# Tanh recurrence, state-space convolution, gated scan and mixture-of-experts layer

A Trainium2 kernel in raw Bass, and a series of changes to it. Each change is traced through the code, then its result is given.

The tensor engine runs a 512-step tanh recurrence in PSUM banks 0 and 1. The vector engine transposes each step's sums and the scalar engine applies the tanh, while the sync engine streams input steps into the two halves of `xst`. The same loops build convolution kernels, which go through `k_pad` in DRAM and return as Toeplitz blocks. The convolution result is added into `xtok`, a gated scan runs over it, a shared expert is added, and sixteen routed experts are added through `slots_in` and `slots_out`. The five engine streams are written by hand, and counting semaphores order the streams: 16 per DMA, 1 per compute instruction that signals, compared with running totals computed from the loop index.

## The inputs

The reference program's inputs, by name, type and shape:

~~~text
x: float32 [8, 512, 256]
cond_1024: float32 [8, 256]
L0_cond_Wx: float32 [256, 256]
L0_cond_Wh: float32 [256, 256]
L0_cond_b: float32 [256]
L0_attn_A_log: float32 [64]
L0_attn_D: float32 [256]
L0_attn_C_re: float32 [256, 64]
L0_attn_C_im: float32 [256, 64]
L0_attn_log_dt: float32 [256]
L0_cond2_W_f: float32 [256, 256]
L0_cond2_b_f: float32 [256]
L0_cond2_W_i: float32 [256, 256]
L0_cond2_b_i: float32 [256]
L0_cond2_W_h: float32 [256, 256]
L0_cond2_b_h: float32 [256]
L0_ffn_router_w: float32 [256, 16]
L0_ffn_router_b: float32 [16]
L0_ffn_w_gate: float32 [16, 256, 352]
L0_ffn_w_up: float32 [16, 256, 352]
L0_ffn_w_down: float32 [16, 352, 256]
L0_ffn_sw_gate: float32 [256, 352]
L0_ffn_sw_up: float32 [256, 352]
L0_ffn_sw_down: float32 [352, 256]
~~~

## The kernel

This version passes the check below. Parts that the changes do not touch are left out, as marked.

~~~python
from contextlib import ExitStack
import concourse.bass as bass
from concourse import mybir
F32 = mybir.dt.float32
I32 = mybir.dt.int32
BF16 = mybir.dt.bfloat16
ACT = mybir.ActivationFunctionType
ALU = mybir.AluOpType
AX = mybir.AxisListType
P = 128
B, S, D = 8, 512, 256
C = D // P
TB = S // P
R = B * TB
Q = 32
J = P // Q
W = D // J
FILL = 256
G = 8
NST = 64
NH = NST // Q
NG = D // J
CG = 4
NCH = NG // CG
F = 352
FT = [(0, 128), (128, 128), (256, 96)]
NE, K = 16, 2
CAP = int(-(-1.25 * B * S * K // NE))
CT = CAP // P
HALF = CAP // 2
N = B * S
EPS = 1e-8
EARLY = 2
def build(nc, x_tok, x_steps, h0_rec, h0_gate, wx_d, wh_d, b_rec_d, a_bc_d, a_q_d, dt_bc_d, dt_q_d, c_q_d, d_k_d,
          gate_w, gate_b, router_w, router_b, sh_gate, sh_up, sh_down, ex_gate, ex_up, ex_down,
          ident_d, consts_d, iota_t_d, tri_d, resets_d, iota_e_d, out, stage):
    k_pad = nc.dram_tensor("k_pad", [D, 2 * P], F32).ap()
    slots_in = nc.dram_tensor("slots_in", [NE * CAP, D], F32).ap()
    slots_out = nc.dram_tensor("slots_out", [NE * CAP, D], F32).ap()
    with ExitStack() as ctx:
        def sb(name, shape, dt=F32):
            return ctx.enter_context(nc.sbuf_tensor(name, shape, dt))
        def sem(name):
            return ctx.enter_context(nc.semaphore(name))
        xtok = sb("xtok", [P, R, D])
        big = sb("big", [P, R * D])
        uT = big[:, :].rearrange("p (k t b) -> p k t b", k=C, b=B)
# ... lines 48 to 80 left out
        hring = sb("hring", [P, 2 * G, C, B])
        def part(at, shape):
            n = 1
            for s in shape:
                n *= s
            v = arena[:, at:at + n]
            if len(shape) == 2:
                return v.rearrange("p (a b) -> p a b", a=shape[0])
            if len(shape) == 3:
                return v.rearrange("p (a b c) -> p a b c", a=shape[0], b=shape[1])
            if len(shape) == 4:
                return v.rearrange("p (a b c d) -> p a b c d", a=shape[0], b=shape[1], c=shape[2])
            return v
# ... lines 94 to 122 left out
        NGB = 8
        gath = mid[:, 0:NGB * D].rearrange("p (z d) -> p z d", z=NGB)
        ps = ctx.enter_context(nc.psum_tensor("ps", [P, 8, 512], F32))
        names = """s_const s_x s_ps0 s_zero s_dtm s_dta s_lam s_kq s_kqe s_kc s_kmm s_kev s_sum s_zt s_h s_xdone s_hist
            s_utr s_uev s_ust s_pa s_pe s_qa s_qe s_tmm s_st s_xc s_qmm s_y s_ytr s_x1 s_c s_out
            s_x1tr s_x1ev s_gmm s_fic s_r s_ap s_ip s_new s_q s_w s_cs s_hid s_htr s_hev s_hadd s_lg s_lge s_ltr s_z s_e s_cnt s_rank s_idx
            s_sw s_smm s_ssil s_sact s_sdn s_sacc s_sc s_zf
            s_xtr s_xev s_emm s_esil s_eact s_edn s_eev s_comb""".split()
        sems = {n: sem(n) for n in names}
        (s_const, s_x, s_ps0, s_zero, s_dtm, s_dta, s_lam, s_kq, s_kqe, s_kc, s_kmm, s_kev, s_sum, s_zt, s_h, s_xdone, s_hist,
         s_utr, s_uev, s_ust, s_pa, s_pe, s_qa, s_qe, s_tmm, s_st, s_xc, s_qmm, s_y, s_ytr, s_x1, s_c, s_out,
         s_x1tr, s_x1ev, s_gmm, s_fic, s_r, s_ap, s_ip, s_new, s_q, s_w, s_cs, s_hid, s_htr, s_hev, s_hadd, s_lg, s_lge, s_ltr, s_z, s_e, s_cnt, s_rank, s_idx,
         s_sw, s_smm, s_ssil, s_sact, s_sdn, s_sacc, s_sc, s_zf,
         s_xtr, s_xev, s_emm, s_esil, s_eact, s_edn, s_eev, s_comb) = [sems[n] for n in names]
        s_xs = [sem("s_xs0"), sem("s_xs1")]
        s_kst = sem("s_kst")
        s_late = sem("s_late")
        s_t0 = [sem("s_t00"), sem("s_t01")]
        s_yst = [sem("s_yst0"), sem("s_yst1")]
# ... lines 142 to 145 left out
        loads = ((wx, wx_d), (brow, b_rec_d), (tri, tri_d), (wh, wh_d), (h0r, h0_rec), (a_q, a_q_d), (dt_q, dt_q_d), (a_bc, a_bc_d),
                 (dt_bc, dt_bc_d), (c_q, c_q_d), (d_k, d_k_d), (consts, consts_d), (iota_t, iota_t_d))
        late = ((ident, ident_d), (h0g, h0_gate), (gw, gate_w), (gb, gate_b), (rw, router_w), (rb, router_b),
                (resets, resets_d), (iota_e, iota_e_d))
        LOADED, LATE = 16 * len(loads), 16 * len(late)
        @block.sync
        def _(sp):
            for z in range(2):
                sp.dma_start(xst[:, z], x_steps[z]).then_inc(s_xs[z], 16)
            for dst, src in loads:
                sp.dma_start(dst[:], src).then_inc(s_const, 16)
            sp.wait_ge(s_zero, 1)
            sp.dma_start(k_pad[:, 0:P].rearrange("(c p) t -> p c t", p=P), zero[:, 0:C * P].rearrange("p (c t) -> p c t", c=C)).then_inc(s_kst, 16)
            for dst, src in late:
                sp.dma_start(dst[:], src).then_inc(s_late, 16)
            sp.dma_start(xtok[:], x_tok).then_inc(s_x, 16)
            sp.wait_ge(s_kst, 16)
            kv = k_pad[:, P:2 * P].rearrange("(c q j) t -> j c q t", c=J, j=CG)
            def ahead(i, z):
                sp.wait_ge(s_xdone, 2 * i + z + 1)
                sp.dma_start(xst[:, z], x_steps[bass.ds(2 * i + 2 + z, 1)].rearrange("o p k t b -> (o p) k t b")).then_inc(s_xs[z], 16)
            with sp.Fori(0, NCH) as i:
                for z in range(2):
                    ahead(i, z)
                sp.wait_ge(s_kev, i + 1)
                for j in range(CG):
                    sp.dma_start(kv[j, :, bass.ds(i, 1)].rearrange("c q t -> (c q) t"), ksb[Q * j:Q * j + J]).then_inc(s_kst, 16)
            with sp.Fori(NCH, S // G // 2 - 1) as i:
                for z in range(2):
                    ahead(i, z)
            for e in range(NE):
                sp.dma_start(slots_in[e * CAP:(e + 1) * CAP].rearrange("(p t) d -> p (t d)", p=P), zero[:]).then_inc(s_zf, 16)
            sp.wait_ge(s_kst, 16 + 16 * CG * NCH)
            kt = bass.AP(k_pad.tensor, 1, [[1, P], [2 * P * NG, J], [2 * P, NG], [1, P]])
            def toeplitz(z, chunk):
                for g in range(CG):
                    sp.dma_start(tp[:, z, g, :, 0:P], kt[:, :, bass.ds(chunk * CG + g, 1), :].rearrange("p j o t -> p j (o t)")).then_inc(s_t0[z], 16)
            for z in range(2):
                toeplitz(z, z)
            with sp.Fori(1, NCH // 2) as i:
                for z in range(2):
                    sp.wait_ge(s_tmm, 2 * i + z - 1)
                    toeplitz(z, 2 * i + z)
            if stage == 1:
                sp.wait_ge(s_x1, NCH)
                sp.dma_start(out, xtok[:]).then_inc(s_out, 16)
                sp.wait_ge(s_out, 16)
                return
            if stage == 2:
                sp.wait_ge(s_hid, 2 * B)
                sp.dma_start(out.rearrange("p r d -> p (r d)"), big[:]).then_inc(s_out, 16)
                sp.wait_ge(s_out, 16)
# ... lines 198 to 202 left out
            def weights(z, e):
                sp.dma_start(ewg[:, z], ex_gate[bass.ds(e, 1)].rearrange("o p c f -> (o p) c f")).then_inc(s_ew[z], 16)
                sp.dma_start(ewu[:, z], ex_up[bass.ds(e, 1)].rearrange("o p c f -> (o p) c f")).then_inc(s_ew[z], 16)
                sp.dma_start(ewd[:, z], ex_down[bass.ds(e, 1)].rearrange("o p c f -> (o p) c f")).then_inc(s_ew[z], 16)
            def inputs(z, e):
                sp.dma_start(xg[:, z], slots_in[bass.ds(e * CAP, CAP)].rearrange("(t p) d -> p t d", p=P)).then_inc(s_xg[z], 16)
            sp.wait_ge(s_idx, 1)
            for z in range(2):
# ... lines 211 to 214 left out
            def results(z, e):
                sp.dma_start(slots_out[bass.ds(e * CAP, CAP)].rearrange("(t p) d -> p t d", p=P), yo[:, z]).then_inc(s_yst[z], 16)
            with sp.Fori(0, NE // 2 - 1) as i:
                for z in range(2):
# ... lines 219 to 227 left out
            for r in range(R):
                sp.wait_ge(s_comb, 2 * r + 2)
                sp.dma_start(out[:, r], xtok[:, r]).then_inc(s_out, 16)
            sp.wait_ge(s_out, 16 * R)
        @block.gpsimd
        def _(pool):
            pool.memset(zero[:], 0.0).then_inc(s_zero, 1)
            def decay_args(z, chunk, done):
                d = dta_q[:, bass.ds(CG * chunk, CG), :].rearrange("p g h -> p (g h)")
                pool.tensor_tensor(qx[:, z], d.unsqueeze(2).to_broadcast([P, CG * NH, P]), iota_t[:].unsqueeze(1).to_broadcast([P, CG * NH, P]), ALU.mult).then_inc(done, 1)
            def power_args(z, chunk):
                pool.tensor_tensor(tp[:, z, :, :, P:P + NST].rearrange("p g j n -> p (g j) n"), dt_bc[:, bass.ds(CG * chunk, CG), :].rearrange("p g j -> p (g j)").unsqueeze(2).to_broadcast([P, CG * J, NST]),
                                   a_bc[:].unsqueeze(1).to_broadcast([P, CG * J, NST]), ALU.mult).then_inc(s_pa, 1)
            pool.wait_ge(s_const, LOADED)
            pool.wait_ge(s_dta, 1)
            decay_args(0, 0, s_kq)
# ... lines 244 to 253 left out
            def conv_args(s, z):
                pool.wait_ge(s_zero, 1)
                pool.wait_ge(s_tmm, s + 1)
                power_args(z, s + 2)
                pool.wait_ge(s_zero, 1)
                pool.wait_ge(s_qmm, 2 * s + 2)
                decay_args(z, s + 2, s_qa)
# ... lines 261 to 263 left out
            if stage == 1:
                return
            def gate_products(n, b, z, first):
                v = lambda m: gbuf[:, z, m]
                pool.wait_ge(s_zero, 1)
# ... lines 269 to 281 left out
            def hidden_sum(n, b, z):
                pool.wait_ge(s_zero, 1)
                pool.wait_ge(s_cs, n + 1)
                pool.tensor_tensor(hidT[:, z, bass.ds(TB * b, TB), :].rearrange("p r t -> p (r t)"), gbuf[:, z, 7], gbuf[:, z, 6], ALU.add).then_inc(s_hid, 1)
            for z in range(2):
                gate_products(z, 0, z, z == 0)
# ... lines 288 to 293 left out
            for n in range(2 * B):
                b, c = n // 2, n % 2
                pool.wait_ge(s_hev, n + 1)
                pool.tensor_tensor(xtok[:, 4 * b:4 * b + 4, c * P:(c + 1) * P], xtok[:, 4 * b:4 * b + 4, c * P:(c + 1) * P],
                                   hid_tok[:, 4 * b:4 * b + 4, c * P:(c + 1) * P], ALU.add).then_inc(s_hadd, 1)
            for b in range(EARLY):
                for f, (f0, fw) in enumerate(FT):
                    nf = 3 * b + f
                    pool.wait_ge(s_ssil, nf + 1)
                    if b >= 1:
                        pool.wait_ge(s_sdn, b)
                    pool.tensor_tensor(sact3[0:fw, f], ssil[0:fw, nf % 2], sup[0:fw, nf % 2], ALU.mult).then_inc(s_sact, 1)
            pool.wait_ge(s_zf, 16 * NE)
            pool.wait_ge(s_idx, 1)
            for r in range(R):
                for k in range(K):
                    pool.indirect_dma_start(out=slots_in[:, :], out_offset=bass.IndirectOffsetOnAxis(ap=idx[:, k, r:r + 1], axis=0),
                                            in_=hid_tok[:, r, :], in_offset=None, bounds_check=NE * CAP - 1, oob_is_err=False).then_inc(s_sc, 16)
            for z in range(2):
                pool.wait_ge(s_yst[z], 8 * NE)
            for n in range(K * R):
                r, k = n // 2, n % 2
                if n >= NGB:
                    pool.wait_ge(s_comb, n - NGB + 1)
                pool.indirect_dma_start(out=gath[:, n % NGB], out_offset=None, in_=slots_out[:, :],
                                        in_offset=bass.IndirectOffsetOnAxis(ap=idx[:, 2 + k, r:r + 1], axis=0)).then_inc(s_g[n % NGB], 16)
        @block.tensor
        def _(pe):
            pe.wait_ge(s_const, LOADED)
            pe.wait_ge(s_ps0, 1)
            pe.wait_ge(s_zero, 1)
            zero16 = zero[:].bitcast(BF16)
            def keep_up(columns):
                nc.tensor.matmul(ps[:, 6, 0:columns], zero16[:, 0:P], zero16[:, 0:columns], start=True, stop=True)
            def kernel_sums():
                for h in range(NH):
                    for j in range(CG):
                        last = nc.tensor.matmul(ps[Q * j:Q * j + J, 2, 0:P], cblk[:, j, h], qx[:, 0, NH * j + h], start=h == 0, stop=h == NH - 1, tile_position=(0, Q * j))
                last.then_inc(s_kmm, 1)
            def xpart(bank, t):
                for k in range(C):
                    for j in range(J):
                        nc.tensor.matmul(ps[Q * j:Q * j + B, bank, t * W:(t + 1) * W], xst[:, bank, k, t], wx[:, k, j * W:(j + 1) * W],
                                         start=t == 0 and k == 0, stop=False, skip_group_check=True, tile_position=(0, Q * j))
                for j in range(J):
                    last = nc.tensor.matmul(ps[Q * j:Q * j + B, bank, t * W:(t + 1) * W], tri[0:1, 1, 0:B], brow[:, j * W:(j + 1) * W],
                                            start=False, stop=False, skip_group_check=True, tile_position=(0, Q * j))
                return last
            pe.wait_ge(s_xs[0], 16)
            for t in range(G):
                last = xpart(0, t)
            last.then_inc(s_xdone, 1)
            def steps(i, bank, more, kernel):
                for t in range(G):
                    n = bank * G + t
                    pe.wait_ge(s_h, 2 * G * i + n + 1)
                    for k in range(C):
                        for j in range(J):
                            last = nc.tensor.matmul(ps[Q * j:Q * j + B, bank, t * W:(t + 1) * W], hring[:, (n - 1) % (2 * G), k], wh[:, k, j * W:(j + 1) * W],
                                                    start=False, stop=True, skip_group_check=True, tile_position=(0, Q * j))
                    last.then_inc(s_sum, 1)
                    if more:
                        if t == 0:
                            pe.wait_ge(s_xs[1 - bank], 16 * i + 16 + 16 * bank)
                        last = xpart(1 - bank, t)
                        if t == G - 1:
                            last.then_inc(s_xdone, 1)
                    if kernel and n == 11:
                        pe.wait_ge(s_ps0, 1)
                        pe.wait_ge(s_kqe, i + 1)
                        pe.wait_ge(s_kc, i + 1)
                        kernel_sums()
                    keep_up(FILL)
            IT = S // G // 2
            with pe.Fori(0, NCH) as i:
                for bank in range(2):
                    steps(i, bank, True, True)
            with pe.Fori(NCH, IT - 1) as i:
                for bank in range(2):
                    steps(i, bank, True, False)
            for bank in range(2):
                steps(IT - 1, bank, bank == 0, False)
            pe.wait_ge(s_hist, 2 * IT)
            pe.wait_ge(s_late, LATE)
            n = 0
            for tb in range(TB):
# ... lines 380 to 387 left out
            def own_block(s, z, wait):
# ... lines 389 to 391 left out
                for g in range(CG):
                    if wait and g % 2 == 0:
                        pe.wait_ge(s_y, 2 * s - 3 + g // 2)
                    o = (g % 2) * (P + NST)
# ... lines 396 to 415 left out
            def by_time(s, z, wait):
                pe.wait_ge(s_y, 2 * s + 2)
                if wait:
                    pe.wait_ge(s_x1, s - 1)
                for g in range(CG):
                    last = nc.tensor.transpose(ps[:, 4 + z, g * P:(g + 1) * P], ysb[:, z, g], ident[:])
                last.then_inc(s_ytr, 1)
                for _ in range(2):
                    keep_up(512)
# ... lines 425 to 442 left out
            def x1_turned(b):
                for c in range(C):
                    if b >= 3:
                        pe.wait_ge(s_hev, 2 * (b - 3) + c + 1)
                    elif b >= 1:
                        pe.wait_ge(s_x1ev, 2 * (b - 1) + c + 1)
                    for tb in range(TB):
                        last = nc.tensor.transpose(ps[:, 6 + c, tb * P:(tb + 1) * P], xtok[:, 4 * b + tb, c * P:(c + 1) * P], ident[:])
                    last.then_inc(s_x1tr, 1)
            def hid_turned(b):
                pe.wait_ge(s_hid, 2 * b + 2)
                for c in range(C):
                    pe.wait_ge(s_x1ev, min(2 * (b + 2) + c + 1, 2 * B))
                    if b >= B - 2:
                        pe.wait_ge(s_hev, 2 * (b - 1) + c + 1)
                    for tb in range(TB):
                        last = nc.tensor.transpose(ps[:, 6 + c, tb * P:(tb + 1) * P], hidT[:, c, 4 * b + tb, :], ident[:])
                    last.then_inc(s_htr, 1)
# ... lines 461 to 486 left out
            for q in range(2):
                for tb in range(TB):
                    last = nc.tensor.transpose(ps[:, 6 + q, tb * P:(tb + 1) * P], lgT[:, q, tb * P:(tb + 1) * P], ident[:])
            last.then_inc(s_ltr, 1)
            pe.wait_ge(s_sw, 48)
            nf = 0
            for b in range(B):
                for f, (f0, fw) in enumerate(FT):
                    if nf >= 2:
                        pe.wait_ge(s_sact, nf - 1)
                    for h, w in enumerate((swg, swu)):
                        for c in range(C):
                            last = nc.tensor.matmul(ps[0:fw, 2 * h + nf % 2, :], w[:, c, f0:f0 + fw], hidT[:, c, 4 * b:4 * b + 4, :].rearrange("p r t -> p (r t)"), start=c == 0, stop=c == C - 1)
                    last.then_inc(s_smm, 1)
                    nf += 1
                pe.wait_ge(s_sact, nf)
                if b >= 1:
                    pe.wait_ge(s_sacc, b)
                for tb in range(TB):
                    for f, (f0, fw) in enumerate(FT):
                        last = nc.tensor.matmul(ps[:, 4 + tb // 2, (tb % 2) * D:(tb % 2 + 1) * D], sact3[0:fw, f, tb * P:(tb + 1) * P], swd[0:fw, f], start=f == 0, stop=f == 2)
                last.then_inc(s_sdn, 1)
                if b == 0:
                    pe.wait_ge(s_cnt, 1)
                    for h in range(2):
                        last = nc.tensor.matmul(ps[:, 6 + h, :], tri[:, h], rt[:, 9], start=True, stop=True)
                    last.then_inc(s_rank, 1)
            def expert(i, z, first):
                pe.wait_ge(s_xg[z], 16 * i + 16)
                units = [[(0, t, t) for t in range(4)], [(1, t, t) for t in range(4)], [(0, 4, 0), (1, 4, 1)]]
                for u, tiles in enumerate(units):
                    if not (first and u < 2):
                        pe.wait_ge(s_xev, 6 * i + 3 * z + u - 1)
                    for c, t, at in tiles:
                        last = nc.tensor.transpose(ps[:, 6 + (z + u) % 2, at * P:(at + 1) * P], xg[:, z, t, c * P:(c + 1) * P], ident[:])
                    last.then_inc(s_xtr, 1)
                pe.wait_ge(s_xev, 6 * i + 3 * z + 3)
                pe.wait_ge(s_ew[z], 48 * i + 48)
                for m in range(6):
                    hf, f = m // 3, m % 3
                    f0, fw = FT[f]
                    if not (first and m < 2):
                        pe.wait_ge(s_eact, 12 * i + 6 * z + m - 1)
                    for h, w in enumerate((ewg, ewu)):
                        for c in range(C):
                            last = nc.tensor.matmul(ps[0:fw, 2 * h + m % 2, 0:HALF], w[:, z, c, f0:f0 + fw], xgT[:, c, hf * HALF:(hf + 1) * HALF], start=c == 0, stop=c == C - 1)
                    last.then_inc(s_emm, 1)
                pe.wait_ge(s_eact, 12 * i + 6 * z + 6)
                for t in range(CT):
                    if not (first and t < 2):
                        pe.wait_ge(s_eev, 10 * i + 5 * z + t - 1)
                    for f, (f0, fw) in enumerate(FT):
                        last = nc.tensor.matmul(ps[:, 4 + (z + t) % 2, 0:D], eact[0:fw, f, t * P:(t + 1) * P], ewd[0:fw, z, f], start=f == 0, stop=f == 2)
                    last.then_inc(s_edn, 1)
            expert(0, 0, True)
            expert(0, 1, False)
            with pe.Fori(1, NE // 2) as i:
                for z in range(2):
                    expert(i, z, False)
        @block.scalar
        def _(act):
            act.preload_act_table(ACT.Tanh)
            act.wait_ge(s_const, LOADED)
            nc.scalar.activation(a_bc[:], a_bc[:], ACT.Exp).then_inc(s_dtm, 1)
            nc.scalar.activation(a_q[:], a_q[:], ACT.Exp).then_inc(s_dtm, 1)
            nc.scalar.activation(dt_bc[:], dt_bc[:], ACT.Exp).then_inc(s_dtm, 1)
            nc.scalar.activation(dt_q[:], dt_q[:], ACT.Exp).then_inc(s_dtm, 1)
            act.wait_ge(s_dta, 1)
            nc.scalar.activation(lam[:], dta_q[:], ACT.Exp, scale=-float(P)).then_inc(s_lam, 1)
            def steps(i, kernel):
                for n in range(2 * G):
                    act.wait_ge(s_zt, 2 * G * i + n + 1)
                    nc.scalar.activation(hring[:, n], zt[:, n % 2].rearrange("p (k q) -> p k q", k=C)[:, :, 0:B], ACT.Tanh).then_inc(s_h, 1)
                    if kernel and 2 <= n < 2 + CG * NH:
                        if n == 2:
                            act.wait_ge(s_kq, i + 1)
                        last = nc.scalar.activation(qx[:, 0, n - 2], qx[:, 0, n - 2], ACT.Exp, scale=-1.0)
                        if n == 1 + CG * NH:
                            last.then_inc(s_kqe, 1)
            with act.Fori(0, NCH) as i:
                steps(i, True)
            with act.Fori(NCH, S // G // 2) as i:
                steps(i, False)
            def powers(s, z):
                act.wait_ge(s_pa, s + 1)
                nc.scalar.activation(tp[:, z, :, :, P:P + NST], tp[:, z, :, :, P:P + NST], ACT.Exp, scale=consts[:, 4:5]).then_inc(s_pe, 1)
            def decays(s, z):
                act.wait_ge(s_qa, s + 1)
                nc.scalar.activation(qx[:, z], qx[:, z], ACT.Exp, scale=-1.0).then_inc(s_qe, 1)
            def sums_out(s, z, wait):
                if wait:
                    act.wait_ge(s_ytr, s - 1)
                for hb in range(2):
                    act.wait_ge(s_qmm, 2 * s + hb + 1)
                    nc.scalar.activation(ysb[:, z, 2 * hb:2 * hb + 2], ps[:, 2 * z + hb, 0:2 * (P + NST)].rearrange("p (g t) -> p g t", g=2)[:, :, 0:P], ACT.Copy).then_inc(s_y, 1)
# ... lines 582 to 598 left out
            def x1_out(b):
                for c in range(C):
                    act.wait_ge(s_zero, 1)
                    act.wait_ge(s_x1tr, 2 * b + c + 1)
                    nc.scalar.activation(x1T[:, c, bass.ds(TB * b, TB), :], ps[:, 6 + c, :].rearrange("p (r t) -> p r t", r=TB), ACT.Copy).then_inc(s_x1ev, 1)
            def gates(n, z, wait):
                act.wait_ge(s_gmm, n + 1)
                if wait:
                    act.wait_ge(s_new, n - 1)
                for q, function in enumerate((ACT.Sigmoid, ACT.Sigmoid, ACT.Identity)):
                    nc.scalar.activation(gbuf[:, z, q if q < 2 else 3], ps[:, 3 * z + q, :], function, bias=gb[:, q, z:z + 1]).then_inc(s_fic, 1)
            def hid_out(b):
                for c in range(C):
                    act.wait_ge(s_zero, 1)
                    act.wait_ge(s_htr, 2 * b + c + 1)
                    nc.scalar.activation(hid_tok[:, bass.ds(TB * b, TB), c * P:(c + 1) * P], ps[:, 6 + c, :].rearrange("p (r d) -> p r d", r=TB), ACT.Copy).then_inc(s_hev, 1)
            x1_out(0)
            x1_out(1)
# ... lines 617 to 635 left out
            for nf in range(3 * B):
# ... lines 637 to 643 left out
                silu.then_inc(s_ssil, 1)
            def expert(i, z, first):
                for m in range(6):
                    fw = FT[m % 3][1]
                    act.wait_ge(s_emm, 12 * i + 6 * z + m + 1)
                    if not (first and m < 2):
                        act.wait_ge(s_eact, 12 * i + 6 * z + m - 1)
                    nc.scalar.activation(esil[0:fw, m % 2], ps[0:fw, m % 2, 0:HALF], ACT.Silu).then_inc(s_esil, 1)
                for t in range(CT):
                    act.wait_ge(s_edn, 10 * i + 5 * z + t + 1)
                    if t == 0 and not first_two(i, z, first):
                        act.wait_ge(s_yst[z], 16 * i)
                    nc.scalar.activation(yo[:, z, t], ps[:, 4 + (z + t) % 2, 0:D], ACT.Copy).then_inc(s_eev, 1)
            def first_two(i, z, first):
                return isinstance(i, int) and i == 0
            expert(0, 0, True)
# ... lines 660 to 664 left out
        def _(dve):
            chain = [0]
            def link(ins):
                ins.then_inc(s_c, 1)
                chain[0] = chain[0] + 1
                dve.wait_ge(s_c, chain[0])
            nc.vector.memset(ps[:, 0:4], 0.0).then_inc(s_ps0, 1)
            dve.wait_ge(s_const, LOADED)
            nc.vector.memset(xc[:], 0.0)
            nc.vector.tensor_copy(hring[:, 2 * G - 1], h0r[:]).then_inc(s_h, 1)
            dve.wait_ge(s_dtm, 4)
            nc.vector.tensor_tensor(dta_q[:], dt_q[:].unsqueeze(2).to_broadcast([P, NG, NH]), a_q[:].unsqueeze(1).to_broadcast([P, NG, NH]), ALU.mult).then_inc(s_dta, 1)
            def kernel_states(i):
                c = c_q[:, bass.ds(CG * i, CG), :].rearrange("p g h -> p (g h)")
                nc.vector.tensor_tensor(cblk.rearrange("p g h j -> p (g h) j"), c.unsqueeze(2).to_broadcast([P, CG * NH, J]), consts[:, 0:J].unsqueeze(1).to_broadcast([P, CG * NH, J]), ALU.mult).then_inc(s_kc, 1)
            def kernel_out(i):
                dve.wait_ge(s_kmm, i + 1)
                dve.wait_ge(s_kst, 16 * CG * i + 16)
                nc.vector.tensor_scalar(ksb[:, 1:P], ps[:, 2, 1:P], 1.0, None, ALU.mult)
                nc.vector.tensor_tensor(ksb[:, 0:1], ps[:, 2, 0:1], d_k[:, bass.ds(i, 1)], ALU.add).then_inc(s_kev, 1)
            IT = S // G // 2
            def keep(i, half):
                dve.wait_ge(s_h, 2 * G * i + G * half + G + 1)
                nc.vector.tensor_scalar(uT[:, :, bass.ds(i * (-2 * G) + (S - G - G * half), G), :], hring[:, G * half:G * half + G][:, ::-1].rearrange("p t k b -> p k t b"), 1.0, None, ALU.mult).then_inc(s_hist, 1)
            def turn(i, n):
                dve.wait_ge(s_sum, 2 * G * i + n + 1)
                bank, t = n // G, n % G
                nc.vector.transpose(zt[:, n % 2], ps[:, bank, t * W:(t + 1) * W]).then_inc(s_zt, 1)
            def steps(i, kernel):
                for n in range(2 * G):
                    turn(i, n)
                    if n == G:
                        keep(i, 0)
                    if kernel and n == 4:
                        kernel_states(i)
                    if kernel and n == 13:
                        kernel_out(i)
                keep(i, 1)
# ... lines 703 to 716 left out
            def states(z, chunk):
                nc.vector.tensor_scalar(ust[:, z].rearrange("p g j r -> p (g j r)"), u_tok[:, bass.ds(CG * chunk, CG)].rearrange("p g j r -> p (g j r)"), 1.0, None, ALU.mult).then_inc(s_ust, 1)
            def carry(chunk, z):
                dve.wait_ge(s_tmm, chunk + 1)
# ... lines 721 to 724 left out
                sv = stt[:, z].rearrange("p n (b t) -> p n b t", t=TB)
                lv = lam[:, bass.ds(CG * chunk, CG), :].rearrange("p g h -> p (g h)").unsqueeze(2).to_broadcast([P, CG * NH, B])
                for tb in range(1, TB - 1):
                    link(nc.vector.tensor_tensor(ctmp, sv[:, :, :, tb - 1], lv, ALU.mult))
                    link(nc.vector.tensor_tensor(sv[:, :, :, tb], sv[:, :, :, tb], ctmp, ALU.add))
                cv = c_q[:, bass.ds(CG * chunk, CG), :].rearrange("p g h -> p (g h)").unsqueeze(2).unsqueeze(3).to_broadcast([P, CG * NH, B, TB - 1])
                nc.vector.tensor_tensor(xc[:, z].rearrange("p n (b t) -> p n b t", t=TB)[:, :, :, 1:TB], sv[:, :, :, 0:TB - 1], cv, ALU.mult).then_inc(s_xc, 1)
            def add_x(chunk, z):
                dve.wait_ge(s_ytr, chunk + 1)
                for j in range(J):
                    xv = xtok[:, :, bass.ds(NG * j + CG * chunk, CG)].rearrange("p r g -> p g r")
                    last = nc.vector.tensor_tensor(xv, ps[:, 4 + z, :].rearrange("p (g j r) -> p j g r", g=CG, j=J)[:, j], xv, ALU.add)
                last.then_inc(s_x1, 1)
            dve.wait_ge(s_uev, 16)
            dve.wait_ge(s_x, 16)
            PER = 5
            base = chain[0]
            for z in range(2):
                states(z, z)
            for s in range(2):
                carry(s, s)
                states(s, s + 2)
            assert chain[0] == base + 2 * PER
            with dve.Fori(1, NCH // 2 - 1) as i:
                chain[0] = i * (2 * PER) + base
                for z in range(2):
                    carry(2 * i + z, z)
# ... lines 752 to 759 left out
            if stage == 1:
                return
            zeros = zero[:, 0:512]
            def sums(n, z):
                dve.wait_ge(s_w, n + 1)
                nc.vector.tensor_tensor_scan(gbuf[:, z, 7], gbuf[:, z, 5], zeros, 0.0, ALU.add, ALU.add).then_inc(s_cs, 1)
            def gate(n, b, z, first):
                v = lambda m: gbuf[:, z, m]
                dve.wait_ge(s_fic, 3 * n + 2)
                link(nc.vector.scalar_tensor_tensor(v(2), v(0), EPS, v(1), ALU.add, ALU.add))
                nc.vector.reciprocal(v(2), v(2)).then_inc(s_r, 1)
                if not first:
                    sums(n - 1, 1 - z)
                dve.wait_ge(s_ap, n + 1)
                link(nc.vector.tensor_scalar(v(4), v(4), EPS, None, ALU.add))
                nc.vector.tensor_tensor_scan(v(7)[:, ::-1], v(4)[:, ::-1], zeros, 1.0, ALU.mult, ALU.add).then_inc(s_q, 1)
                nc.vector.tensor_tensor_scan(v(6), v(4), zeros, h0g[:, z, bass.ds(b, 1)], ALU.mult, ALU.add)
# ... lines 777 to 787 left out
            def shared_sum(b):
                dve.wait_ge(s_sdn, b + 1)
                dve.wait_ge(s_hadd, 2 * b + 2)
                for q in range(2):
                    last = nc.vector.tensor_tensor(xtok[:, 4 * b + 2 * q:4 * b + 2 * q + 2, :], ps[:, 4 + q, :].rearrange("p (r d) -> p r d", r=2), xtok[:, 4 * b + 2 * q:4 * b + 2 * q + 2, :], ALU.add)
                last.then_inc(s_sacc, 1)
# ... lines 794 to 826 left out
            for k in range(K):
                link(nc.vector.tensor_tensor(v(10 + k), v(4 + k), v(3), ALU.mult))
                link(nc.vector.tensor_reduce(row(7 + k), v(10 + k), AX.X, ALU.add))
                link(nc.vector.tensor_scalar(row(9), row(7 + k), float(CAP), None, ALU.is_lt))
                nc.vector.tensor_scalar(row(10), row(7 + k), float(CAP - 1), float(NE * CAP), ALU.min, ALU.add)
                link(nc.vector.tensor_tensor(row(11 + k), row(3), row(4), ALU.add))
                link(nc.vector.tensor_scalar(row(11 + k), row(11 + k), 1e-9, None, ALU.add))
                link(nc.vector.reciprocal(row(11 + k), row(11 + k)))
                link(nc.vector.tensor_tensor(row(11 + k), row(11 + k), row(3 + k), ALU.mult))
                link(nc.vector.tensor_tensor(wt[:, k], row(11 + k), row(9), ALU.mult))
                link(nc.vector.scalar_tensor_tensor(row(13), row(5 + k), float(CAP), row(10), ALU.mult, ALU.add))
                nc.vector.tensor_copy(idx[:, 2 + k], row(13))
                link(nc.vector.tensor_scalar(row(14), row(9), -float(2 * NE * CAP), float(2 * NE * CAP), ALU.mult, ALU.add))
                link(nc.vector.tensor_tensor(row(15), row(14), row(13), ALU.add))
                last = nc.vector.tensor_copy(idx[:, k], row(15))
            last.then_inc(s_idx, 1)
            for b in range(1, B):
                if b >= EARLY:
                    for f, (f0, fw) in enumerate(FT):
                        nf = 3 * b + f
                        dve.wait_ge(s_ssil, nf + 1)
                        dve.wait_ge(s_sdn, b)
                        nc.vector.tensor_tensor(sact3[0:fw, f], ssil[0:fw, nf % 2], ps[0:fw, 2 + nf % 2, :], ALU.mult).then_inc(s_sact, 1)
                shared_sum(b)
            def expert(i, z, first):
                for u in range(3):
                    dve.wait_ge(s_xtr, 6 * i + 3 * z + u + 1)
                    if u == 0 and not first:
                        dve.wait_ge(s_emm, 12 * i + 6 * z)
                    pv = ps[:, 6 + (z + u) % 2]
                    if u < 2:
                        ins = nc.vector.tensor_copy(xgT[:, u, 0:4 * P], pv)
                    else:
                        ins = nc.vector.tensor_copy(xgT[:, :, 4 * P:5 * P], pv[:, 0:2 * P].rearrange("p (c t) -> p c t", c=C))
                    ins.then_inc(s_xev, 1)
                for m in range(6):
                    hf, f = m // 3, m % 3
                    fw = FT[f][1]
                    dve.wait_ge(s_esil, 12 * i + 6 * z + m + 1)
                    if m == 0 and not first:
                        dve.wait_ge(s_edn, 10 * i + 5 * z)
                    nc.vector.tensor_tensor(eact[0:fw, f, hf * HALF:(hf + 1) * HALF], esil[0:fw, m % 2], ps[0:fw, 2 + m % 2, 0:HALF], ALU.mult).then_inc(s_eact, 1)
            expert(0, 0, True)
            expert(0, 1, False)
            with dve.Fori(1, NE // 2) as i:
                for z in range(2):
                    expert(i, z, False)
            for n in range(K * R):
                r, k = n // 2, n % 2
                dve.wait_ge(s_g[n % NGB], 16 * (n // NGB) + 16)
                if k == 1:
                    dve.wait_ge(s_comb, n)
                nc.vector.scalar_tensor_tensor(xtok[:, r], gath[:, n % NGB], wt[:, k, r:r + 1], xtok[:, r], ALU.mult, ALU.add).then_inc(s_comb, 1)
STAGE = 0
def kernel(x, cond_1024, L0_cond_Wx, L0_cond_Wh, L0_cond_b, L0_attn_A_log, L0_attn_D, L0_attn_C_re, L0_attn_C_im,
           L0_attn_log_dt, L0_cond2_W_f, L0_cond2_b_f, L0_cond2_W_i, L0_cond2_b_i, L0_cond2_W_h, L0_cond2_b_h,
           L0_ffn_router_w, L0_ffn_router_b, L0_ffn_w_gate, L0_ffn_w_up, L0_ffn_w_down, L0_ffn_sw_gate,
           L0_ffn_sw_up, L0_ffn_sw_down):
    import numpy as np
    import concourse.bacc as bacc
    from concourse.bass_utils import run_bass_kernel_spmd
    f32 = np.float32
    def rows(w):
        return np.asarray(w).reshape(C, P, -1).transpose(1, 0, 2)
    def rec(w):
        return np.asarray(w).reshape(J, C, Q, -1).transpose(0, 2, 1, 3).reshape(P, C, -1)
    def down(w):
        w = np.asarray(w)
        w = np.concatenate([w, np.zeros((3 * P - F, D), f32)])
        return w.reshape(3, P, D).transpose(1, 0, 2)
    x = np.asarray(x)
    cond = np.asarray(cond_1024)
    a_log, c_re, dt = np.asarray(L0_attn_A_log), np.asarray(L0_attn_C_re), np.asarray(L0_attn_log_dt)
    d_k = np.zeros((J, Q, NCH), f32)
    d_k[:, :J] = np.asarray(L0_attn_D).reshape(J, NCH, CG).transpose(2, 0, 1)
# ... lines 902 to 908 left out
    arrays = {
# ... lines 910 to 917 left out
        "a_q": np.tile(a_log.reshape(NH, Q).T, (J, 1)),
# ... lines 919 to 941 left out
    args = [nc.dram_tensor(n, a.shape, mybir.dt.from_np(a.dtype), kind="ExternalInput").ap() for n, a in arrays.items()]
    out = nc.dram_tensor("out", [P, R, D], F32, kind="ExternalOutput").ap()
# ... lines 944 to 949 left out
~~~

## The check

Each version is built for the chip and then run in the instruction-level simulator with its race detector on. The run must end, and the outputs must be finite and agree with the reference within bounds. A version can fail by a data race (a PSUM bank conflict among them), a semaphore race, a deadlock, NaN or inf, wrong values, a read of memory that it has not written, or a refusal by the build. The simulator fills memory that was never written with NaN and refuses most reads of bytes that still belong to an earlier tile.

## Change 1, to the kernel above

~~~diff
--- before.py
+++ after.py
@@ -319,7 +319,6 @@
                                         in_offset=bass.IndirectOffsetOnAxis(ap=idx[:, 2 + k, r:r + 1], axis=0)).then_inc(s_g[n % NGB], 16)
         @block.tensor
         def _(pe):
-            pe.wait_ge(s_const, LOADED)
             pe.wait_ge(s_ps0, 1)
             pe.wait_ge(s_zero, 1)
             zero16 = zero[:].bitcast(BF16)
~~~

The change removes the tensor engine's opening wait for `LOADED` on `s_const`, leaving its waits on `s_ps0` and `s_zero`. Two things are to be checked: whether the first reads of `wh` in `steps` follow the load of `wh` by way of `s_h`, and whether the first `xpart` calls read `wx`, `tri` and `brow` only after their loads have landed.

`steps` issues its `wh` matmuls behind `pe.wait_ge(s_h, 2 * G * i + n + 1)`, a wait for 1 at the first step. The first increment of `s_h` is on the vector engine's copy of `h0r` into `hring[:, 2 * G - 1]`, which stands behind `dve.wait_ge(s_const, LOADED)`. `LOADED` is 16 × 13 = 208, the total of all thirteen loads, so `wh` has landed when `s_h` reads 1. This place holds.

The `xpart(0, t)` calls come before any wait on `s_h`. Ahead of them the stream now waits for `s_ps0`, `s_zero` and `s_xs[0]`. `s_ps0` comes from a memset that the vector engine issues before its own `s_const` wait, `s_zero` from Pool's first memset, and `s_xs[0]` from the load of `xst[:, 0]`, issued ahead of the `wx` load. All three can be complete while the DMA of `wx` is still writing. The first matmul of `xpart` reads `wx` unordered with that load, which is a data race; `brow` and `tri` are exposed in the same way.

Verdict: it fails with a data race.

Result: the version failed with a data race.

~~~text
RaceCondition: Single-core race (core 0)
READ(wx) without proper synchronization with prior op WRITE(wx) that updates s_const to 16, but this READ only waited on s_const >= 0. The prior op is SDMA packets on HWDGE queue of SP (qSPDynamicHW) engines 0,1,2,3,4,5,6,7,8,9,10,11,12,13,14,15 (#2 on engine 0).
Prior Instruction I-54 :  SP DMACopy out=[dt.float32@wx_set:[[512, 128], [1, 512]]] in=[dt.float32@in_wx_set:[[512, 128], [1, 512]]] queue=qSPDynamicHW mode=Copy oob_is_err=True cce_op=AluOpType.bypass single_packet=False ant_dge_precooked=True  update:S[s_const]+=16
Current Instruction I-1126 :  PE Matmult wait:S[s_xs0]>=16 out=[dt.float32@ps_set:[[4096, 8], [1, 64]]] in=[dt.float32@wx_set:[[512, 128], [1, 64]], dt.float32@xst_set:[[256, 128], [1, 8]]] start_tensor_calc=True stop_tensor_calc=False tile_size=(128, 32) tile_position=(0, 0) 
~~~

## Change 2, to the kernel above

~~~diff
--- before.py
+++ after.py
@@ -30,6 +30,7 @@
 HALF = CAP // 2
 N = B * S
 EPS = 1e-8
+TURNS = [[(0, t, 6, t) for t in range(4)], [(1, t, 7, t) for t in range(4)], [(c, 4, 4, 2 + c) for c in range(2)]]
 EARLY = 2
 def build(nc, x_tok, x_steps, h0_rec, h0_gate, wx_d, wh_d, b_rec_d, a_bc_d, a_q_d, dt_bc_d, dt_q_d, c_q_d, d_k_d,
           gate_w, gate_b, router_w, router_b, sh_gate, sh_up, sh_down, ex_gate, ex_up, ex_down,
@@ -156,9 +157,6 @@
                 sp.dma_start(dst[:], src).then_inc(s_const, 16)
             sp.wait_ge(s_zero, 1)
             sp.dma_start(k_pad[:, 0:P].rearrange("(c p) t -> p c t", p=P), zero[:, 0:C * P].rearrange("p (c t) -> p c t", c=C)).then_inc(s_kst, 16)
-            for dst, src in late:
-                sp.dma_start(dst[:], src).then_inc(s_late, 16)
-            sp.dma_start(xtok[:], x_tok).then_inc(s_x, 16)
             sp.wait_ge(s_kst, 16)
             kv = k_pad[:, P:2 * P].rearrange("(c q j) t -> j c q t", c=J, j=CG)
             def ahead(i, z):
@@ -170,6 +168,9 @@
                 sp.wait_ge(s_kev, i + 1)
                 for j in range(CG):
                     sp.dma_start(kv[j, :, bass.ds(i, 1)].rearrange("c q t -> (c q) t"), ksb[Q * j:Q * j + J]).then_inc(s_kst, 16)
+            for dst, src in late:
+                sp.dma_start(dst[:], src).then_inc(s_late, 16)
+            sp.dma_start(xtok[:], x_tok).then_inc(s_x, 16)
             with sp.Fori(NCH, S // G // 2 - 1) as i:
                 for z in range(2):
                     ahead(i, z)
@@ -511,15 +512,13 @@
                     for h in range(2):
                         last = nc.tensor.matmul(ps[:, 6 + h, :], tri[:, h], rt[:, 9], start=True, stop=True)
                     last.then_inc(s_rank, 1)
-            def expert(i, z, first):
+            def inputs_turned(i, z):
                 pe.wait_ge(s_xg[z], 16 * i + 16)
-                units = [[(0, t, t) for t in range(4)], [(1, t, t) for t in range(4)], [(0, 4, 0), (1, 4, 1)]]
-                for u, tiles in enumerate(units):
-                    if not (first and u < 2):
-                        pe.wait_ge(s_xev, 6 * i + 3 * z + u - 1)
-                    for c, t, at in tiles:
-                        last = nc.tensor.transpose(ps[:, 6 + (z + u) % 2, at * P:(at + 1) * P], xg[:, z, t, c * P:(c + 1) * P], ident[:])
+                for tiles in TURNS:
+                    for c, t, bank, at in tiles:
+                        last = nc.tensor.transpose(ps[:, bank, at * P:(at + 1) * P], xg[:, z, t, c * P:(c + 1) * P], ident[:])
                     last.then_inc(s_xtr, 1)
+            def expert(i, z, first, more):
                 pe.wait_ge(s_xev, 6 * i + 3 * z + 3)
                 pe.wait_ge(s_ew[z], 48 * i + 48)
                 for m in range(6):
@@ -531,18 +530,23 @@
                         for c in range(C):
                             last = nc.tensor.matmul(ps[0:fw, 2 * h + m % 2, 0:HALF], w[:, z, c, f0:f0 + fw], xgT[:, c, hf * HALF:(hf + 1) * HALF], start=c == 0, stop=c == C - 1)
                     last.then_inc(s_emm, 1)
-                pe.wait_ge(s_eact, 12 * i + 6 * z + 6)
+                if more:
+                    inputs_turned(i + z, 1 - z)
                 for t in range(CT):
+                    pe.wait_ge(s_eact, 12 * i + 6 * z + (3 if (t + 1) * P <= HALF else 6))
                     if not (first and t < 2):
                         pe.wait_ge(s_eev, 10 * i + 5 * z + t - 1)
                     for f, (f0, fw) in enumerate(FT):
                         last = nc.tensor.matmul(ps[:, 4 + (z + t) % 2, 0:D], eact[0:fw, f, t * P:(t + 1) * P], ewd[0:fw, z, f], start=f == 0, stop=f == 2)
                     last.then_inc(s_edn, 1)
-            expert(0, 0, True)
-            expert(0, 1, False)
-            with pe.Fori(1, NE // 2) as i:
-                for z in range(2):
-                    expert(i, z, False)
+            inputs_turned(0, 0)
+            for z in range(2):
+                expert(0, z, z == 0, True)
+            with pe.Fori(1, NE // 2 - 1) as i:
+                for z in range(2):
+                    expert(i, z, False, True)
+            for z in range(2):
+                expert(NE // 2 - 1, z, False, z == 0)
         @block.scalar
         def _(act):
             act.preload_act_table(ACT.Tanh)
@@ -848,17 +852,19 @@
                         dve.wait_ge(s_sdn, b)
                         nc.vector.tensor_tensor(sact3[0:fw, f], ssil[0:fw, nf % 2], ps[0:fw, 2 + nf % 2, :], ALU.mult).then_inc(s_sact, 1)
                 shared_sum(b)
-            def expert(i, z, first):
-                for u in range(3):
+            def inputs_out(i, z, first):
+                for u, tiles in enumerate(TURNS):
                     dve.wait_ge(s_xtr, 6 * i + 3 * z + u + 1)
                     if u == 0 and not first:
                         dve.wait_ge(s_emm, 12 * i + 6 * z)
-                    pv = ps[:, 6 + (z + u) % 2]
+                    c, t, bank, at = tiles[0]
+                    n = len(tiles)
                     if u < 2:
-                        ins = nc.vector.tensor_copy(xgT[:, u, 0:4 * P], pv)
+                        ins = nc.vector.tensor_copy(xgT[:, u, 0:n * P], ps[:, bank, 0:n * P])
                     else:
-                        ins = nc.vector.tensor_copy(xgT[:, :, 4 * P:5 * P], pv[:, 0:2 * P].rearrange("p (c t) -> p c t", c=C))
+                        ins = nc.vector.tensor_copy(xgT[:, :, t * P:(t + 1) * P], ps[:, bank, at * P:(at + n) * P].rearrange("p (c t) -> p c t", c=C))
                     ins.then_inc(s_xev, 1)
+            def expert(i, z, first, more):
                 for m in range(6):
                     hf, f = m // 3, m % 3
                     fw = FT[f][1]
@@ -866,11 +872,16 @@
                     if m == 0 and not first:
                         dve.wait_ge(s_edn, 10 * i + 5 * z)
                     nc.vector.tensor_tensor(eact[0:fw, f, hf * HALF:(hf + 1) * HALF], esil[0:fw, m % 2], ps[0:fw, 2 + m % 2, 0:HALF], ALU.mult).then_inc(s_eact, 1)
-            expert(0, 0, True)
-            expert(0, 1, False)
-            with dve.Fori(1, NE // 2) as i:
-                for z in range(2):
-                    expert(i, z, False)
+                if more:
+                    inputs_out(i + z, 1 - z, False)
+            inputs_out(0, 0, True)
+            for z in range(2):
+                expert(0, z, z == 0, True)
+            with dve.Fori(1, NE // 2 - 1) as i:
+                for z in range(2):
+                    expert(i, z, False, True)
+            for z in range(2):
+                expert(NE // 2 - 1, z, False, z == 0)
             for n in range(K * R):
                 r, k = n // 2, n % 2
                 dve.wait_ge(s_g[n % NGB], 16 * (n // NGB) + 16)
~~~

The change turns the next expert's inputs before the current down projection, with the third unit in PSUM bank 4, and moves the `late` and `xtok` loads. Two things are to be checked: whether `inputs_out` finishes reading bank 4 before the down matmuls write that bank, and whether `shared_sum` finishes reading bank 4 before the first `inputs_turned` writes there.

In the expert loop, unit 2 fills columns 256 to 511 of bank 4, and the down matmuls then write `ps[:, 4 + (z + t) % 2, 0:D]`, bank 4 at `t` = 0 for `z` = 0. Those matmuls wait for `s_eact` and `s_eev`. DVE runs `inputs_out` after its six `s_eact` increments, so neither count follows the copy of unit 2. This place is broken.

The other place is met first, because `inputs_turned(0, 0)` precedes every `expert` call. `shared_sum` reads banks 4 and 5; `pe.wait_ge(s_sacc, b)` reaches at most 7, covering `shared_sum(0)` to `shared_sum(6)`. `inputs_turned(0, 0)` then waits for `s_xg[0]` alone. That load brings rows that Pool scatters behind `s_zf` and `s_idx`, and DVE raises `s_idx` before `shared_sum(1)`. Unit 2's transposes can therefore write bank 4 while `shared_sum(7)` reads it. By the Trainium skill's page "PSUM — Partial Sum Buffer", two engines on one bank and quadrant collide even at disjoint columns.

Verdict: it fails with a data race.

Result: the version failed with a data race.

~~~text
PsumBankConflict: PSUM bank conflict (core 0): DVE READ(ps) and the earlier PE WRITE(ps) both use PSUM bank 4, partitions 0-31, and nothing orders them: the earlier instruction is PE instruction #12388 and engine DVE is only synchronized with PE instructions through #12378. Two engines may not access one 2048-byte PSUM bank within the same 32-partition quadrant at the same time, reads included and whether or not their bytes overlap (here partitions 0-127 on PE and 0-127 on DVE): the bank is one single-ported RAM per partition and the hardware does not arbitrate. On trn2 the NEFF runs to completion and NRT reports TRAINIUM_NC_ERROR_TYPE_PSUM_COLLISION (NRT_EXEC_COMPLETED_WITH_ERR, code 1004), a colliding read can return corrupted data and a colliding Activation or DVE write is mostly dropped; measured for every pairing of a PE write, an Activation read or write and a DVE read or write in one block, clean across quadrants and across banks. Order the two with a semaphore wait, or put them on different banks. (neuron-cc's scheduler fences such pairs, in a pass concourse does not run; Tile serializes the accesses to each PSUM bank.)
[cut]
~~~

## Change 3, to the kernel above

~~~diff
--- before.py
+++ after.py
@@ -30,6 +30,7 @@
 HALF = CAP // 2
 N = B * S
 EPS = 1e-8
+TURNS = [[(0, t, 6, t) for t in range(4)], [(1, t, 7, t) for t in range(4)], [(c, 4, 6, c) for c in range(2)]]
 EARLY = 2
 def build(nc, x_tok, x_steps, h0_rec, h0_gate, wx_d, wh_d, b_rec_d, a_bc_d, a_q_d, dt_bc_d, dt_q_d, c_q_d, d_k_d,
           gate_w, gate_b, router_w, router_b, sh_gate, sh_up, sh_down, ex_gate, ex_up, ex_down,
@@ -156,9 +157,6 @@
                 sp.dma_start(dst[:], src).then_inc(s_const, 16)
             sp.wait_ge(s_zero, 1)
             sp.dma_start(k_pad[:, 0:P].rearrange("(c p) t -> p c t", p=P), zero[:, 0:C * P].rearrange("p (c t) -> p c t", c=C)).then_inc(s_kst, 16)
-            for dst, src in late:
-                sp.dma_start(dst[:], src).then_inc(s_late, 16)
-            sp.dma_start(xtok[:], x_tok).then_inc(s_x, 16)
             sp.wait_ge(s_kst, 16)
             kv = k_pad[:, P:2 * P].rearrange("(c q j) t -> j c q t", c=J, j=CG)
             def ahead(i, z):
@@ -170,6 +168,9 @@
                 sp.wait_ge(s_kev, i + 1)
                 for j in range(CG):
                     sp.dma_start(kv[j, :, bass.ds(i, 1)].rearrange("c q t -> (c q) t"), ksb[Q * j:Q * j + J]).then_inc(s_kst, 16)
+            for dst, src in late:
+                sp.dma_start(dst[:], src).then_inc(s_late, 16)
+            sp.dma_start(xtok[:], x_tok).then_inc(s_x, 16)
             with sp.Fori(NCH, S // G // 2 - 1) as i:
                 for z in range(2):
                     ahead(i, z)
@@ -511,15 +512,15 @@
                     for h in range(2):
                         last = nc.tensor.matmul(ps[:, 6 + h, :], tri[:, h], rt[:, 9], start=True, stop=True)
                     last.then_inc(s_rank, 1)
-            def expert(i, z, first):
+            def inputs_turned(i, z, units):
                 pe.wait_ge(s_xg[z], 16 * i + 16)
-                units = [[(0, t, t) for t in range(4)], [(1, t, t) for t in range(4)], [(0, 4, 0), (1, 4, 1)]]
-                for u, tiles in enumerate(units):
-                    if not (first and u < 2):
-                        pe.wait_ge(s_xev, 6 * i + 3 * z + u - 1)
-                    for c, t, at in tiles:
-                        last = nc.tensor.transpose(ps[:, 6 + (z + u) % 2, at * P:(at + 1) * P], xg[:, z, t, c * P:(c + 1) * P], ident[:])
+                for u in units:
+                    if u == 2:
+                        pe.wait_ge(s_xev, 6 * i + 3 * z + 1)
+                    for c, t, bank, at in TURNS[u]:
+                        last = nc.tensor.transpose(ps[:, bank, at * P:(at + 1) * P], xg[:, z, t, c * P:(c + 1) * P], ident[:])
                     last.then_inc(s_xtr, 1)
+            def expert(i, z, first, more):
                 pe.wait_ge(s_xev, 6 * i + 3 * z + 3)
                 pe.wait_ge(s_ew[z], 48 * i + 48)
                 for m in range(6):
@@ -531,18 +532,25 @@
                         for c in range(C):
                             last = nc.tensor.matmul(ps[0:fw, 2 * h + m % 2, 0:HALF], w[:, z, c, f0:f0 + fw], xgT[:, c, hf * HALF:(hf + 1) * HALF], start=c == 0, stop=c == C - 1)
                     last.then_inc(s_emm, 1)
-                pe.wait_ge(s_eact, 12 * i + 6 * z + 6)
+                if more:
+                    inputs_turned(i + z, 1 - z, (0, 1))
                 for t in range(CT):
+                    pe.wait_ge(s_eact, 12 * i + 6 * z + (3 if (t + 1) * P <= HALF else 6))
                     if not (first and t < 2):
                         pe.wait_ge(s_eev, 10 * i + 5 * z + t - 1)
                     for f, (f0, fw) in enumerate(FT):
                         last = nc.tensor.matmul(ps[:, 4 + (z + t) % 2, 0:D], eact[0:fw, f, t * P:(t + 1) * P], ewd[0:fw, z, f], start=f == 0, stop=f == 2)
                     last.then_inc(s_edn, 1)
-            expert(0, 0, True)
-            expert(0, 1, False)
-            with pe.Fori(1, NE // 2) as i:
-                for z in range(2):
-                    expert(i, z, False)
+                    if more and t == 0:
+                        inputs_turned(i + z, 1 - z, (2,))
+            inputs_turned(0, 0, (0, 1, 2))
+            for z in range(2):
+                expert(0, z, z == 0, True)
+            with pe.Fori(1, NE // 2 - 1) as i:
+                for z in range(2):
+                    expert(i, z, False, True)
+            for z in range(2):
+                expert(NE // 2 - 1, z, False, z == 0)
         @block.scalar
         def _(act):
             act.preload_act_table(ACT.Tanh)
@@ -848,17 +856,19 @@
                         dve.wait_ge(s_sdn, b)
                         nc.vector.tensor_tensor(sact3[0:fw, f], ssil[0:fw, nf % 2], ps[0:fw, 2 + nf % 2, :], ALU.mult).then_inc(s_sact, 1)
                 shared_sum(b)
-            def expert(i, z, first):
-                for u in range(3):
+            def inputs_out(i, z, first):
+                for u, tiles in enumerate(TURNS):
                     dve.wait_ge(s_xtr, 6 * i + 3 * z + u + 1)
                     if u == 0 and not first:
                         dve.wait_ge(s_emm, 12 * i + 6 * z)
-                    pv = ps[:, 6 + (z + u) % 2]
+                    c, t, bank, at = tiles[0]
+                    n = len(tiles)
                     if u < 2:
-                        ins = nc.vector.tensor_copy(xgT[:, u, 0:4 * P], pv)
+                        ins = nc.vector.tensor_copy(xgT[:, u, 0:n * P], ps[:, bank, 0:n * P])
                     else:
-                        ins = nc.vector.tensor_copy(xgT[:, :, 4 * P:5 * P], pv[:, 0:2 * P].rearrange("p (c t) -> p c t", c=C))
+                        ins = nc.vector.tensor_copy(xgT[:, :, t * P:(t + 1) * P], ps[:, bank, at * P:(at + n) * P].rearrange("p (c t) -> p c t", c=C))
                     ins.then_inc(s_xev, 1)
+            def expert(i, z, first, more):
                 for m in range(6):
                     hf, f = m // 3, m % 3
                     fw = FT[f][1]
@@ -866,11 +876,16 @@
                     if m == 0 and not first:
                         dve.wait_ge(s_edn, 10 * i + 5 * z)
                     nc.vector.tensor_tensor(eact[0:fw, f, hf * HALF:(hf + 1) * HALF], esil[0:fw, m % 2], ps[0:fw, 2 + m % 2, 0:HALF], ALU.mult).then_inc(s_eact, 1)
-            expert(0, 0, True)
-            expert(0, 1, False)
-            with dve.Fori(1, NE // 2) as i:
-                for z in range(2):
-                    expert(i, z, False)
+                if more:
+                    inputs_out(i + z, 1 - z, False)
+            inputs_out(0, 0, True)
+            for z in range(2):
+                expert(0, z, z == 0, True)
+            with dve.Fori(1, NE // 2 - 1) as i:
+                for z in range(2):
+                    expert(i, z, False, True)
+            for z in range(2):
+                expert(NE // 2 - 1, z, False, z == 0)
             for n in range(K * R):
                 r, k = n // 2, n % 2
                 dve.wait_ge(s_g[n % NGB], 16 * (n // NGB) + 16)
~~~

The change turns the next expert's inputs around the current down projection, reusing bank 6 for the third unit, splits the `s_eact` wait by tile, and moves the `late` and `xtok` loads. Two things are to be checked: whether the `s_xev` wait in `inputs_turned` covers the copy of bank 6's first unit, and whether each `s_eact` count covers the `eact` columns its down matmuls read.

`inputs_out` increments `s_xev` three times per expert, so 6 × i + 3 × z increments precede expert (i, z). Its first copy, from bank 6, raises the count to 6 × i + 3 × z + 1, the value that `inputs_turned` waits for at `u == 2` before writing bank 6 again. The next expert's unit 0 follows the `6 * i + 3 * z + 3` wait at the head of `expert`, which covers all three copies. The wait after tile 0 is reachable: DVE gets to that copy after six `eact` products, whose matmuls the tensor engine has already issued.

DVE writes `eact` with `hf, f = m // 3, m % 3`. Three increments fill columns 0 to 319 for every `f`; six fill all 640. Tiles 0 and 1 end at columns 128 and 256, within `HALF` = 320, and wait for 3. Tile 2 reads columns 256 to 383 and waits for 6, as do tiles 3 and 4. Each count covers its columns. The moved loads still total 128 on `s_late` and 16 on `s_x`.

Verdict: it passes the check.

Result: the version passed the check.

## Change 4, on top of change 3

~~~diff
--- before.py
+++ after.py
@@ -29,7 +29,9 @@
 CT = CAP // P
 HALF = CAP // 2
 N = B * S
+PIECES = 8
 EPS = 1e-8
+WARM = 16
 TURNS = [[(0, t, 6, t) for t in range(4)], [(1, t, 7, t) for t in range(4)], [(c, 4, 6, c) for c in range(2)]]
 EARLY = 2
 def build(nc, x_tok, x_steps, h0_rec, h0_gate, wx_d, wh_d, b_rec_d, a_bc_d, a_q_d, dt_bc_d, dt_q_d, c_q_d, d_k_d,
@@ -168,14 +170,15 @@
                 sp.wait_ge(s_kev, i + 1)
                 for j in range(CG):
                     sp.dma_start(kv[j, :, bass.ds(i, 1)].rearrange("c q t -> (c q) t"), ksb[Q * j:Q * j + J]).then_inc(s_kst, 16)
+            with sp.Fori(NCH, NCH + PIECES) as i:
+                for z in range(2):
+                    ahead(i, z)
+                sp.dma_start(xtok[:, bass.ds(i * (R // PIECES) - NCH * (R // PIECES), R // PIECES)], x_tok[:, bass.ds(i * (R // PIECES) - NCH * (R // PIECES), R // PIECES)]).then_inc(s_x, 16)
+            with sp.Fori(NCH + PIECES, S // G // 2 - 1) as i:
+                for z in range(2):
+                    ahead(i, z)
             for dst, src in late:
                 sp.dma_start(dst[:], src).then_inc(s_late, 16)
-            sp.dma_start(xtok[:], x_tok).then_inc(s_x, 16)
-            with sp.Fori(NCH, S // G // 2 - 1) as i:
-                for z in range(2):
-                    ahead(i, z)
-            for e in range(NE):
-                sp.dma_start(slots_in[e * CAP:(e + 1) * CAP].rearrange("(p t) d -> p (t d)", p=P), zero[:]).then_inc(s_zf, 16)
             sp.wait_ge(s_kst, 16 + 16 * CG * NCH)
             kt = bass.AP(k_pad.tensor, 1, [[1, P], [2 * P * NG, J], [2 * P, NG], [1, P]])
             def toeplitz(z, chunk):
@@ -183,6 +186,8 @@
                     sp.dma_start(tp[:, z, g, :, 0:P], kt[:, :, bass.ds(chunk * CG + g, 1), :].rearrange("p j o t -> p j (o t)")).then_inc(s_t0[z], 16)
             for z in range(2):
                 toeplitz(z, z)
+            for e in range(NE):
+                sp.dma_start(slots_in[e * CAP:(e + 1) * CAP].rearrange("(p t) d -> p (t d)", p=P), zero[:]).then_inc(s_zf, 16)
             with sp.Fori(1, NCH // 2) as i:
                 for z in range(2):
                     sp.wait_ge(s_tmm, 2 * i + z - 1)
@@ -320,7 +325,6 @@
                                         in_offset=bass.IndirectOffsetOnAxis(ap=idx[:, 2 + k, r:r + 1], axis=0)).then_inc(s_g[n % NGB], 16)
         @block.tensor
         def _(pe):
-            pe.wait_ge(s_const, LOADED)
             pe.wait_ge(s_ps0, 1)
             pe.wait_ge(s_zero, 1)
             zero16 = zero[:].bitcast(BF16)
@@ -340,6 +344,9 @@
                     last = nc.tensor.matmul(ps[Q * j:Q * j + B, bank, t * W:(t + 1) * W], tri[0:1, 1, 0:B], brow[:, j * W:(j + 1) * W],
                                             start=False, stop=False, skip_group_check=True, tile_position=(0, Q * j))
                 return last
+            for _ in range(WARM):
+                keep_up(512)
+            pe.wait_ge(s_const, LOADED)
             pe.wait_ge(s_xs[0], 16)
             for t in range(G):
                 last = xpart(0, t)
@@ -744,7 +751,7 @@
                     last = nc.vector.tensor_tensor(xv, ps[:, 4 + z, :].rearrange("p (g j r) -> p j g r", g=CG, j=J)[:, j], xv, ALU.add)
                 last.then_inc(s_x1, 1)
             dve.wait_ge(s_uev, 16)
-            dve.wait_ge(s_x, 16)
+            dve.wait_ge(s_x, 16 * PIECES)
             PER = 5
             base = chain[0]
             for z in range(2):
~~~

The change loads `xtok` in `PIECES` slices, reorders the `late`, `slots_in` and Toeplitz DMAs, and runs `WARM` matmuls before the tensor engine's `s_const` wait. Two things are to be checked: whether the slices cover all of `xtok` and the `s_x` count waits for every one, and whether everything placed ahead of the `s_const` wait touches only data ordered by `s_ps0` and `s_zero`.

`R // PIECES` is 4. The loop `sp.Fori(NCH, NCH + PIECES)` runs i = 16 to 23, and a slice starts at 4 × i − 64, which gives 0, 4, up to 28. Eight slices of four cover indices 0 to 31 of `xtok`. Each adds 16 to `s_x`, 128 in total, and `dve.wait_ge(s_x, 16 * PIECES)` asks for 128, which needs every slice in full. The two `ahead` loops run 16 to 23 and 24 to 30, the same fifteen trips as the single loop had.

Ahead of the moved `s_const` wait the only matmuls are sixteen `keep_up(512)` calls. Each reads `zero16`, a view of `zero`, which Pool's memset fills before raising `s_zero`, and writes bank 6 with `start=True`. The memset behind `s_ps0` writes banks 0 to 3. `xpart` follows `pe.wait_ge(s_const, LOADED)`, so `wx`, `tri` and `brow` have landed. The reordered DMAs keep their totals: 128 on `s_late`, and 256 on `s_zf`, which Pool awaits.

Verdict: it passes the check.

Result: the version passed the check.

## Change 5, to the kernel above

~~~diff
--- before.py
+++ after.py
@@ -170,6 +170,9 @@
                 sp.wait_ge(s_kev, i + 1)
                 for j in range(CG):
                     sp.dma_start(kv[j, :, bass.ds(i, 1)].rearrange("c q t -> (c q) t"), ksb[Q * j:Q * j + J]).then_inc(s_kst, 16)
+            for dst, src in late:
+                sp.dma_start(dst[:], src).then_inc(s_late, 16)
+            sp.dma_start(xtok[:], x_tok).then_inc(s_x, 16)
             with sp.Fori(NCH, S // G // 2 - 1) as i:
                 for z in range(2):
                     ahead(i, z)
~~~

The change adds another copy of the `late` and `xtok` loads after the sync engine's first `Fori` loop, keeping the earlier copy. Two things are to be checked: whether the wait for `LATE` on `s_late` orders every write of `ident` and the other `late` tensors before their readers, and whether the wait for 16 on `s_x` orders every write of `xtok` before `add_x`.

The eight `late` DMAs run twice, so `s_late` ends at 256 while the tensor engine waits for 128. The second set precedes `sp.Fori(NCH, S // G // 2 - 1)`, whose `ahead(30, z)` loads bring `s_xs[z]` to 16 × 32 = 512. Before `s_late` the tensor engine has waited for both totals: `s_xs[0]` at 16 × 30 + 32 and `s_xs[1]` at 16 × 31 + 16. Those 128-partition loads use all 16 SDMA engines. By the Trainium skill's page "DMA: Bandwidth & Descriptors", a semaphore increment lands only after every earlier write of its SDMA engine. Both sets of `late` writes have therefore landed.

`s_x` ends at 32 against a wait for 16. The vector engine's last `turn` waits for `s_sum` at 512, and the tensor engine raises it that far only after its wait for `s_xs[1]` at 512. The second `xtok` DMA was issued before `ahead(30, 1)`, so it too has landed before `add_x`. Both copies write the same bytes, and `ahead(1, 0)`, behind `s_xdone` at 3, already follows the first.

Verdict: it passes the check.

Result: the version passed the check.

## Change 6, on top of change 4

~~~diff
--- before.py
+++ after.py
@@ -159,6 +159,9 @@
                 sp.dma_start(dst[:], src).then_inc(s_const, 16)
             sp.wait_ge(s_zero, 1)
             sp.dma_start(k_pad[:, 0:P].rearrange("(c p) t -> p c t", p=P), zero[:, 0:C * P].rearrange("p (c t) -> p c t", c=C)).then_inc(s_kst, 16)
+            for dst, src in late:
+                sp.dma_start(dst[:], src).then_inc(s_late, 16)
+            sp.dma_start(xtok[:], x_tok).then_inc(s_x, 16)
             sp.wait_ge(s_kst, 16)
             kv = k_pad[:, P:2 * P].rearrange("(c q j) t -> j c q t", c=J, j=CG)
             def ahead(i, z):
~~~

The change adds a load of the `late` tensors and of the whole of `xtok` before the `k_pad` loop, keeping the later `late` loads and the sliced `xtok` loads. Two things are to be checked: whether `s_x` at `16 * PIECES` means that every write of `xtok` has landed, and whether `s_late` at `LATE` means that every write of the `late` tensors has landed.

`s_x` now receives nine increments of 16, one from the whole load and eight from slices, 144 in total against a wait for 128. The last slice is issued at i = 23, ahead of the `ahead` trips 24 to 30. Their loads use all 16 SDMA engines, and an increment lands behind every earlier write of its engine. The vector engine's last `turn` waits for `s_sum` at 512, which follows the tensor engine's wait for `s_xs[1]` at 512. All `xtok` writes have landed before `add_x`.

`s_late` receives sixteen increments, 256 in total. The first eight reach `LATE` = 128 on their own. The second eight are issued after the last `ahead`, so no `s_xs` count stands behind them. `pe.wait_ge(s_late, LATE)` opens the tensor engine's first work with `ident`, and it passes while the second load of `ident`, which raises the count to 144, may still be writing. That read races with that write. Both loads carry the same bytes, but the race detector requires the order.

Verdict: it fails with a data race.

Result: the version failed with a data race.

~~~text
RaceCondition: Single-core race (core 0)
READ(ident) without proper synchronization with prior op WRITE(ident) that updates s_late to 144, but this READ only waited on s_late >= 128. The prior op is SDMA packets on HWDGE queue of SP (qSPDynamicHW) engines 0,1,2,3,4,5,6,7,8,9,10,11,12,13,14,15 (#159 on engine 0).
Prior Instruction I-196 :  SP DMACopy out=[dt.float32@ident_set:[[128, 128], [1, 128]]] in=[dt.float32@in_ident_set:[[128, 128], [1, 128]]] queue=qSPDynamicHW mode=Copy oob_is_err=True cce_op=AluOpType.bypass single_packet=False ant_dge_precooked=True  update:S[s_late]+=16
[cut]
~~~

## Change 7, on top of change 3

~~~diff
--- before.py
+++ after.py
@@ -157,6 +157,9 @@
                 sp.dma_start(dst[:], src).then_inc(s_const, 16)
             sp.wait_ge(s_zero, 1)
             sp.dma_start(k_pad[:, 0:P].rearrange("(c p) t -> p c t", p=P), zero[:, 0:C * P].rearrange("p (c t) -> p c t", c=C)).then_inc(s_kst, 16)
+            for dst, src in late:
+                sp.dma_start(dst[:], src).then_inc(s_late, 16)
+            sp.dma_start(xtok[:], x_tok).then_inc(s_x, 16)
             sp.wait_ge(s_kst, 16)
             kv = k_pad[:, P:2 * P].rearrange("(c q j) t -> j c q t", c=J, j=CG)
             def ahead(i, z):
~~~

The change issues the `late` and `xtok` loads before the `k_pad` loop and keeps the same loads after that loop. Two things are to be checked: whether `add_x`, behind a wait for 16 on `s_x`, runs only after every write of `xtok` has landed, and whether readers behind the wait for `LATE` on `s_late` run only after every write of the `late` tensors.

`xtok` is loaded twice, so `s_x` ends at 32 and the wait for 16 can pass on one load. The second load is issued before `sp.Fori(NCH, S // G // 2 - 1)`, whose last trip, `ahead(30, 1)`, brings `s_xs[1]` to 512. That load has 128 partitions and runs on all 16 SDMA engines, and the Trainium skill's page "DMA: Bandwidth & Descriptors" states that an increment lands only after every earlier write of its engine. The tensor engine waits for 16 × 31 + 16 = 512 in `steps(IT - 1, 0, ...)` at `t` = 0, before its later `s_sum` increments. The vector engine's last `turn` needs `s_sum` at 512, so both writes of `xtok` precede `add_x`.

`s_late` ends at 256 against `LATE` = 128. The second eight loads also precede `ahead(30, z)`. By the time the tensor engine reaches `pe.wait_ge(s_late, LATE)` it has passed `s_xs[0]` and `s_xs[1]` at 512, so all sixteen loads have landed. The first set is complete before the second is issued: `ahead(1, 0)` waits for `s_xdone` at 3, raised after `s_xs[0]` reached 32.

Verdict: it passes the check.

Result: the version passed the check.
